# A change to a kernel

A Trainium2 kernel in raw Bass. Each change is traced through the code before it is run; then its result is given, and at the end why.

## The inputs

The reference program's inputs, by name, type and shape:

~~~text
x: float32 [2, 1024, 256]
ctx_768: float32 [2, 77, 192]
L0_attn_Wq: float32 [256, 256]
L0_attn_Wk: float32 [256, 256]
L0_attn_Wv: float32 [256, 256]
L0_attn_Wo: float32 [256, 256]
L0_attn_last_k_init: float32 [63, 16, 16]
L0_attn_last_v_init: float32 [63, 16, 16]
L0_xattn_w_q: float32 [256, 1024]
L0_xattn_w_k: float32 [192, 1024]
L0_xattn_w_v: float32 [192, 1024]
L0_xattn_w_out: float32 [1024, 256]
L0_xattn_b_out: float32 [256]
L0_ffn_shared_w1: float32 [256, 1024]
L0_ffn_shared_b1: float32 [1024]
L0_ffn_shared_w2: float32 [1024, 256]
L0_ffn_shared_b2: float32 [256]
L0_ffn_router_w: float32 [256, 8]
L0_ffn_router_b: float32 [8]
L0_ffn_exp_w1: float32 [8, 256, 1024]
L0_ffn_exp_b1: float32 [8, 1024]
L0_ffn_exp_w2: float32 [8, 1024, 256]
L0_ffn_exp_b2: float32 [8, 256]
~~~

## The kernel

This version passes the check below. Parts that the changes do not touch are left out, as marked.

~~~python
import numpy as np
import concourse.bass as bass
from concourse import mybir
from concourse.alu_op_type import AluOpType as ALU
ACT = mybir.ActivationFunctionType
AX = mybir.AxisListType
F32 = mybir.dt.float32
F32R = mybir.dt.float32r
BF16 = mybir.dt.bfloat16
I32 = mybir.dt.int32
U32 = mybir.dt.uint32
P = 128
EPS = 1e-5
MASKED = -1e30
CREDIT = 64
class Region:
    def __init__(self, nc, start, end):
        self.nc, self.at, self.end = nc, start, end
    def place(self, name, shape, dtype):
        size = int(np.prod(shape[1:])) * (2 if dtype == BF16 else 4)
        t = self.nc.alloc_sbuf_tensor_at(name, shape, dtype, offset=self.at)
        self.at += (size + 63) // 64 * 64
        assert self.at <= self.end, (name, self.at, self.end)
        return t
def sweep(eng, base, pairs, body, stages=3, beside=()):
    lag = stages // 2 * 2
    for k in range(lag):
        body(base + k, k % 2, [n <= k for n in range(stages)])
        if k < len(beside):
            beside[k]()
    with eng.Fori(lag // 2, pairs) as j:
        body(base + j * 2, 0, [True] * stages)
        body(base + j * 2 + 1, 1, [True] * stages)
    for k in range(stages - 1):
        body(base + pairs * 2 + k, k % 2, [n > k for n in range(stages)])
def decoder_layer(nc, x, ctx, wq, wk, wv, wo, last_k, last_v, xq, xk, xv, xo, xb,
                  sw1, sb1, sw2, sb2, rw, rb, ew1, eb1, ew2, eb2, out):
    B, L, D = x.shape
    TOK = B * L
    NT = TOK // P
    TB = L // P
    W1, H, DH = last_k.shape
    W = W1 + 1
    DC = D // P
    CK, CD = ctx.shape[1:]
    XA = xq.shape[1]
    XH = 16
    XD = XA // XH
    HP = XA // P
    FL = XH * CK
    FC = -(-FL // P)
    FLAST = FL - (FC - 1) * P
    E, _, FF = ew1.shape
    KF = FF // P
    BLOCKS = (2 * TOK) // P + E
    HROW = 32
    HG = H * HROW // P
    KW = P + W
    b1_rows = nc.dram_tensor("b1_rows", [3, E + 1, FF], BF16, kind="Internal").ap()
    b2_rows = nc.dram_tensor("b2_rows", [3, E + 2, D], BF16, kind="Internal").ap()
    slot_x = nc.dram_tensor("slot_x", [BLOCKS * P, D], F32, kind="Internal").ap()
    slot_y = nc.dram_tensor("slot_y", [BLOCKS * P, D], F32, kind="Internal").ap()
    xf = x.rearrange("b l d -> (b l) d").rearrange("(t p) d -> p t d", p=P)
    of = out.rearrange("b l d -> (b l) d").rearrange("(t p) d -> p t d", p=P)
# ... lines 65 to 67 left out
    X = keep.place("X", [P, NT, D], F32)
    ident = keep.place("ident", [P, P], F32)
    identb = keep.place("identb", [P, P], BF16)
    window = keep.place("window", [P, 2 * KW], BF16)
    ones = keep.place("ones", [P, P], F32)
    onesb = keep.place("onesb", [P, P], BF16)
    before = keep.place("before", [P, P], F32)
    rw_sb = keep.place("rw_sb", [P, DC, E], F32)
    rb_sb = keep.place("rb_sb", [1, E], F32)
# ... lines 77 to 84 left out
    PLACES = 3
    WN = 2 * KF * D
# ... lines 87 to 106 left out
    xn = reg.place("xn", [P, D], F32)
# ... lines 108 to 114 left out
    V = [reg.place(f"V{i}", [P, H, HROW], F32) for i in range(2)]
# ... lines 116 to 127 left out
    KB = reg.place("KB", [P, B, HP, 2 * CK], F32)
# ... lines 129 to 133 left out
    VZ = P + 2 * CK + P
    VB = reg.place("VB", [P, HP, B, VZ], F32)
# ... lines 136 to 147 left out
    XN3 = reg.place("XN3", [P, NT, D], F32)
    r3c = reg.at
    logits = reg.place("logits", [P, NT, E], F32)
    XN3c = reg.place("XN3c", [P, D], F32)
    xn2 = reg.place("xn2", [P, D], F32)
    xt2h = reg.place("xt2h", [P, DC, P], F32R)
    xt2l = reg.place("xt2l", [P, DC, P], F32R)
    negm2 = reg.place("negm2", [P, XH], F32)
    den2 = reg.place("den2", [P, 2, XH], F32)
    prob2 = [reg.place(f"prob2_{i}", [P, XH, CK], F32) for i in range(2)]
    pth = reg.place("pth", [P, FC, P], F32R)
    ptl = reg.place("ptl", [P, FC, P], F32R)
    x3t = reg.place("x3t", [P, DC, P], F32)
    stats2 = reg.place("stats2", [P, 16], F32)
    stats3 = reg.place("stats3", [P, 16], F32)
# ... lines 163 to 191 left out
    PQ = [nc.alloc_psum_tensor(f"PQ{i}", [P, 2, 512], F32) for i in range(4)]
    RT_SHIFTED, RT_SEL = 2, 10
# ... lines 194 to 197 left out
    def sem(name):
        sems[name] = nc.alloc_semaphore(name)
        return sems[name]
    def split_product(pe, o, left, right, start, stop):
        (lh, ll), (rh, rl) = left, right
        pe.matmul(o, lh, rh, start=start, stop=False)
        pe.matmul(o, lh, rl, start=False, stop=False)
        return pe.matmul(o, ll, rh, start=False, stop=stop)
    passed = sem("passed")
    def pass_waits(eng):
        eng.sem_inc(passed, 1)
    ld = {n: sem("ld_" + n) for n in ("x", "w4", "ctx", "last", "lastv", "xq", "xk", "xv", "xo", "bias",
                                      "small", "brow", "b1r")}
# ... lines 211 to 225 left out
    c_names = ("ln", "xn", "xT", "xh", "xl", "S", "max", "sub", "exp", "sum", "rd", "nrm", "pT", "ph", "pl", "o",
# ... lines 227 to 238 left out
    C = CREDIT
    block_ctx = nc.Block()
    block = block_ctx.__enter__()
    CH_WT, CH_WO, CH_CT, CH_KI, CH_WQ, CH_K, CH_V, CH_A, CH_VW = 0, 2, 3, 4, 5, 7, 9, 11, 19
    CHUNKS = 25
    HALF = FL // 2
    VW_CH = [(b, n) for b in range(B) for n in range(0, FC, 4)]
    def vw_rows(n):
        return P if n < FC - 1 else FLAST
    @block.sync
    def _(sp):
# ... lines 250 to 295 left out
        with sp.Fori(0, BLOCKS) as t:
            sp.dma_start(slot_tiles[bass.ds(t, 1)].rearrange("t p d -> p (t d)"), zeros[:, :]).then_inc(zeroed, 16)
        slot_out = slot_y.rearrange("(t p) d -> t p d", p=P)
        with sp.Fori(2 * NT, BLOCKS) as t:
            sp.dma_start(slot_out[bass.ds(t, 1)].rearrange("t p d -> p (t d)"), zeros[:, :]).then_inc(zeroed, 16)
        def raw_weights(e):
            sp.wait_ge(w_split, 2 * (e + 1))
            sp.dma_start(raw[:, 0:DC * FF].rearrange("p (c f) -> p c f", c=DC),
                         ew1[e].rearrange("(c p) f -> p c f", p=P)).then_inc(ld_raw, 16)
            sp.dma_start(raw[:, DC * FF:].rearrange("p (c n) -> p c n", c=KF),
                         ew2[e].rearrange("(c p) n -> p c n", p=P)).then_inc(ld_raw, 16)
        raw_weights(0)
        sp.wait_ge(c["lgc"], C + NT)
        sp.dma_start(b2r[:, :], b2_rows.rearrange("r e f -> r (e f)")).then_inc(ld["b1r"], 16)
        def load_shared(i, par):
            sp.wait_ge(f["xT"], C + i - 1)
            sp.dma_start(xf_sb[par][:, :], XN3[:, bass.ds(i, 1), :].rearrange("p t d -> p (t d)")).then_inc(f_x[par], 16)
        sp.wait_ge(c["x3c"], C + NT)
        with sp.Fori(0, NT // 2) as j:
            load_shared(j * 2, 0)
# ... lines 316 to 320 left out
        def slots(i, par, on):
            if on[0]:
                sp.wait_ge(f["xT"], C + i - 1)
                sp.dma_start(xf_sb[par][:, :], slot_tiles[bass.ds(i - NT, 1)].rearrange("t p d -> p (t d)")).then_inc(f_x[par], 16)
            if on[2]:
                sp.wait_ge(f["y"], C + i - 1)
                sp.dma_start(slot_out[bass.ds(i - 2 - NT, 1)].rearrange("t p d -> p (t d)"), y_sb[par][:, :]).then_inc(f_st[par], 16)
        sweep(sp, NT, pairs, slots)
        sp.wait_ge(g_done, 16 * NT)
    @block.gpsimd
    def _(pool):
# ... lines 332 to 334 left out
        def did(ins):
            nonlocal steps
            steps += 1
            ins.then_inc(made_steps, 1)
# ... lines 339 to 375 left out
        def step(ins):
            nonlocal bias_steps
            bias_steps += 1
            ins.then_inc(p_steps, 1)
            pool.wait_ge(p_steps, bias_steps)
# ... lines 381 to 395 left out
        pool.wait_ge(made, 3)
        def inverse_deviation(st, s, t):
            pool.wait_ge(s, C + t * 4 + 3)
            pool.tensor_tensor(st[:, 8:9], st[:, 7:8], minus_half[:, :], ALU.pow).then_inc(s, 1)
        with pool.Fori(0, NT) as t:
            inverse_deviation(stats, a["ln"], t)
        def split_weights(g):
            if g < PLACES:
                pool.wait_ge(ld_raw, 32 * (g + 1))
            else:
                pool.wait_ge(ld_raw_pool, 32 * (g - PLACES + 1))
            high, low = wts[:, g % PLACES, 0, :], wts[:, g % PLACES, 1, :]
            pool.tensor_copy(high, raw[:, :]).then_inc(w_split, 1)
            pool.wait_ge(w_split, 2 * g + 1)
            pool.tensor_tensor(low, raw[:, :], high.bitcast(F32), ALU.subtract).then_inc(w_split, 1)
        pool.wait_ge(a["x1"], C + NT)
        pool.wait_ge(ld_raw, 32)
        def cross(i, par, on):
            if on[3]:
                inverse_deviation(stats3, c["ln3"], i - 3)
            if on[0]:
                inverse_deviation(stats2, c["ln"], i)
            if on[1]:
                t = i - 1
                pool.wait_ge(c["xn"], C + t + 1)
                xt = X[:, bass.ds(t, 1), :].rearrange("p t d -> p (t d)")
                pool.tensor_tensor(xt, xt, b_out[:, :], ALU.add).then_inc(c["bo"], 1)
                part = bass.ds(t * (WN // NT), WN // NT)
                high, low = wts[:, 0, 0, part], wts[:, 0, 1, part]
                pool.tensor_copy(high, raw[:, part]).then_inc(c["wh"], 1)
                pool.wait_ge(c["wh"], C + t + 1)
                pool.tensor_tensor(low, raw[:, part], high.bitcast(F32), ALU.subtract).then_inc(c["wl"], 1)
            if on[1]:
                pool.wait_ge(c["rd"], C + t + 1)
                pr = prob2[1 - par][:, :, :]
                pool.tensor_tensor(pr, pr, den2[:, 1, :].unsqueeze(2).broadcast_to([P, XH, CK]), ALU.mult).then_inc(c["nrm"], 1)
        sweep(pool, 0, NT // 2, cross, 4)
        pool.wait_ge(c["wl"], C + NT)
        pool.sem_inc(w_split, 2)
        pool.wait_ge(c["x2"], C + NT)
        pool.wait_ge(c["lgc"], C + NT)
        pool.iota(iota8[:, :], pattern=[[1, E]], base=0, channel_multiplier=0,
                  allow_small_or_imprecise_dtypes=True).then_inc(rt_idx, 1)
        pool.wait_ge(rt_idx, 1)
        pool.iota(iotab[:, :], pattern=[[1, BLOCKS]], base=0, channel_multiplier=0,
                  allow_small_or_imprecise_dtypes=True).then_inc(rt_idx, 1)
        pool.wait_ge(rt_idx, 2)
        split_weights(1)
        pool.wait_ge(zeroed, 16 * (2 * BLOCKS - 2 * NT))
        pool.wait_ge(rt_done, 1)
        for t in range(NT):
            for k in range(2):
                pool.indirect_dma_start(slot_x, bass.IndirectOffsetOnAxis(dest[:, k, t:t + 1], 0),
                                        XN3[:, t, :], None).then_inc(scattered, 16)
        def load_weights(g):
            pool.wait_ge(w_split, 2 * g)
            pool.dma_start(raw[:, 0:DC * FF].rearrange("p (c f) -> p c f", c=DC),
                           ew1[g - 1].rearrange("(c p) f -> p c f", p=P)).then_inc(ld_raw_pool, 16)
            pool.dma_start(raw[:, DC * FF:].rearrange("p (c n) -> p c n", c=KF),
                           ew2[g - 1].rearrange("(c p) n -> p c n", p=P)).then_inc(ld_raw_pool, 16)
# ... lines 456 to 471 left out
        for t in range(NT):
            for k, y in enumerate((ya, yb)):
                pool.indirect_dma_start(y[:, t, :], None, slot_y,
                                        bass.IndirectOffsetOnAxis(dest[:, k, t:t + 1], 0)).then_inc(g_y[t], 16)
    self_qkv, self_s, self_t = PQ[0], PQ[1], PQ[2]
    self_o = PQ[3][:, 0, :].rearrange("p (g n) -> p g n", g=HG)
    self_m = PQ[3][:, 1, :]
    BANKS = ((PQ[0][:, 0, :], 0, 6), (PQ[0][:, 1, :], 6, 12), (PQ[1][:, 0, :], 12, XH))
    cross_x = PQ[1][:, 1, 0:D]
    cross_t = (PQ[2][:, 0, :], PQ[2][:, 1, :], PQ[3][:, 0, :])
    TCH = ((0, 4), (4, 8), (8, FC))
    cross_o = PQ[3][:, 1, 0:D]
    cross_l = PQ[1][:, 0, 512 - E:512]
    cross_x3 = PQ[3][:, 0, D:2 * D]
# ... lines 486 to 489 left out
    def tile_of(t):
        return X[:, bass.ds(t, 1), :].rearrange("p t d -> p (t d)")
    def sweep_self_attention(eng, body):
        for k in range(2):
            body(k, k, [n <= k for n in range(3)] + [True])
        for b in range(B):
            with eng.Fori(b * TB // 2 + 1, (b + 1) * TB // 2 - (b + 1) // B) as j:
                body(j * 2, 0, [True] * 4)
                body(j * 2 + 1, 1, [True] * 4)
            if b + 1 < B:
                for k in range(2):
                    body((b + 1) * TB + k, k, [True] * 4, b + 1)
        for k in range(2):
            body(NT - 2 + k, k, [True] * 3 + [k == 0])
        for k in range(2):
            body(NT + k, k, [n > k for n in range(3)] + [False])
    def before_of(stack):
        places = stack[:, :, :].rearrange("p c (n w) -> p c n w", w=W)
        return places[:, :, 0:4:3, :]
    def twice(keys):
        return keys.unsqueeze(2).broadcast_to([P, keys.shape[1], 2, W])
    def unit(i, par, on, w):
        return C + (i - 1) * 8 + w, on[1] if w >= 0 else on[2], 1 - par if w >= 0 else par
    @block.tensor
    def _(pe):
        def begins(n):
            if n >= 4:
                pe.wait_ge(p_act, n - 3)
                pe.wait_ge(p_dve, n - 3)
            return PQ[n % 4]
        pe.wait_ge(made_steps, 15)
        pe.wait_ge(ld["w4"], 64)
        for ch in range(DC):
# ... lines 523 to 529 left out
        ps = begins(CH_WO)
# ... lines 531 to 536 left out
        ps = begins(CH_CT)
# ... lines 538 to 543 left out
        ps = begins(CH_KI)
# ... lines 545 to 549 left out
        for ch in range(2):
# ... lines 551 to 581 left out
        for n, (b, c0) in enumerate(VW_CH):
            ps = begins(CH_VW + n)
            for ch in range(c0, min(c0 + 4, FC)):
                M = vw_rows(ch)
# ... lines 586 to 596 left out
        def self_attention(i, par, on, starts=0):
# ... lines 598 to 612 left out
            def transposed(w):
                n, is_on, _ = unit(i, par, on, w)
                if not is_on:
                    return
                pe.wait_ge(a["exp"], n + 1)
                pe.wait_ge(a[f"ev{w % 2}"], C + (i - 1) * 4 + w // 2)
                for k in range(3):
                    last = pe.transpose(self_t[:, w % 2, k * P:(k + 1) * P], prob[w % 4][:, k * P:(k + 1) * P], ident[:, :])
                last.then_inc(a["tr"], 1)
# ... lines 622 to 694 left out
        def cross(i, par, on):
            if on[1]:
                batch = bass.ds((i - 1) // TB, 1)
                pe.wait_ge(c["xh"], C + i)
                pe.wait_ge(c["xl"], C + i)
                for k, (ps, h0, h1) in enumerate(BANKS):
                    if k == 0:
                        pe.wait_ge(c["exp"], C + (i - 2) * 2 + 1)
                    else:
                        pe.wait_ge(c["sub"], C + (i - 2) * 2 + k)
                    if k == 2:
                        pe.wait_ge(c["lgc"], C + i - 3)
                    for ch in range(DC):
                        right = [m[:, batch, ch, h0 * CK:h1 * CK].rearrange("p b n -> p (b n)") for m in (Ah, Al)]
                        last = split_product(pe, ps[:, 0:(h1 - h0) * CK], (xt2h[:, ch, :], xt2l[:, ch, :]),
                                             right, ch == 0, ch == 1)
                    last.then_inc(c["S"], 1)
            if on[0]:
                pe.wait_ge(c["xn"], C + i + 1)
                pe.wait_ge(c["xl"], C + i)
                for ch in range(DC):
                    last = pe.transpose(cross_x[:, ch * P:(ch + 1) * P], xn2[:, ch * P:(ch + 1) * P], ident[:, :])
                last.then_inc(c["xT"], 1)
            if on[3]:
                pe.wait_ge(c["xn3"], C + i - 2)
                pe.wait_ge(c["pl"], C + (i - 2) * 3)
                for ch in range(DC):
                    last = pe.transpose(cross_x3[:, ch * P:(ch + 1) * P],
                                        XN3c[:, ch * P:(ch + 1) * P], ident[:, :])
                last.then_inc(c["x3T"], 1)
            if on[2]:
                pe.wait_ge(c["nrm"], C + i - 1)
                flat = prob2[par][:, :, :].rearrange("p h k -> p (h k)")
                for k, (c0, c1) in enumerate(TCH):
                    pe.wait_ge(c["pl"], C + (i - 3) * 3 + k + 1)
                    if k == 2 and on[3]:
                        pe.wait_ge(c["x3"], C + i - 2)
                    for n in range(c0, c1):
                        M = vw_rows(n)
                        last = pe.transpose(cross_t[k][0:M, (n - c0) * P:(n - c0 + 1) * P], flat[:, n * P:n * P + M], ident[:, :])
                    last.then_inc(c["pT"], 1)
            if on[3]:
                pe.wait_ge(c["x3"], C + i - 2)
                if on[1]:
                    pe.wait_ge(c["sub"], C + i * 2)
                pe.wait_ge(c["lgc"], C + i - 3)
                pe.matmul(cross_l, ones[0:1, :], rb_sb[:, :], start=True, stop=False)
                for ch in range(DC):
                    last = pe.matmul(cross_l, x3t[:, ch, :], rw_sb[:, ch, :], start=False, stop=ch == 1)
                last.then_inc(c["lg"], 1)
            if on[2]:
                batch = bass.ds((i - 2) // TB, 1)
                pe.wait_ge(c["x2"], C + i - 2)
                for k, (c0, c1) in enumerate(TCH):
                    pe.wait_ge(c["pl"], C + (i - 2) * 3 + k + 1)
                    for n in range(c0, c1):
                        M = vw_rows(n)
                        right = [m[0:M, batch, n, :].rearrange("p b d -> p (b d)") for m in (VWh, VWl)]
                        last = split_product(pe, cross_o, (pth[0:M, n, :], ptl[0:M, n, :]), right, n == 0, n == FC - 1)
                last.then_inc(c["o"], 1)
        pe.wait_ge(ld["small"], 48)
        sweep(pe, 0, NT // 2, cross, 4)
        pe.wait_ge(rt, RT_SEL)
        pe.matmul(rank_ps, before[:, :], sel.rearrange("p t e -> p (t e)"), start=True, stop=True).then_inc(rt_pe, 1)
        pe.matmul(total_ps, ones[:, :], sel.rearrange("p t e -> p (t e)"), start=True, stop=True).then_inc(rt_pe, 1)
        def experts(routed):
            def body(i, par, on):
                def weights_of(block, rows):
                    if not routed:
                        return (lambda part, lo, n: wts[:, 0, part, lo:lo + n]), (lambda n, at: rows[0:3, at:at + n])
                    width = FF if rows is b1r else D
                    at_block = bass.ds(block - NT, 1)
                    stage = pe.value_load(stage_of[0:1, at_block], min_val=1, max_val=E)
                    place = pe.value_load(place_of[0:1, at_block], min_val=0, max_val=PLACES - 1)
                    if rows is b1r:
                        pe.wait_ge(w_split, stage * 2 + 2)
                    return (lambda part, lo, n: wts[:, bass.ds(place, 1), part, lo:lo + n].rearrange("p o n -> p (o n)"),
                            lambda n, at: rows[0:3, bass.ds(stage * width + at, n)])
                if on[1]:
                    weight, bias = weights_of(i - 1, b1r)
                    pe.wait_ge(f["xh"], C + i)
                    pe.wait_ge(f["xl"], C + i)
                    pe.wait_ge(f["act"], C + i - 2)
                    ps = up_banks[1 - par]
                    for n in range(2):
                        pe.matmul(ps[:, n, :], onesb[0:3, :], bias(512, n * 512), start=True, stop=False)
                    for ch in range(DC):
                        for part in range(2):
                            for n in range(2):
                                pe.matmul(ps[:, n, :], fxh[:, ch, :], weight(part, ch * FF + n * 512, 512), start=False, stop=False)
                        for n in range(2):
                            last = pe.matmul(ps[:, n, :], fxl[:, ch, :], weight(0, ch * FF + n * 512, 512), start=False, stop=ch == 1)
                    last.then_inc(f["up"], 1)
                if on[0]:
                    pe.wait_ge(f_x[par], (i - par) * 8 + 16)
                    pe.wait_ge(f["xl"], C + i)
                    for ch in range(DC):
                        last = pe.transpose(ffn_x[:, ch * P:(ch + 1) * P], xf_sb[par][:, ch * P:(ch + 1) * P], ident[:, :])
                    last.then_inc(f["xT"], 1)
                if on[2]:
                    weight, bias = weights_of(i - 2, b2r)
                    pe.wait_ge(f["hl"], C + (i - 1) * 2)
                    pe.wait_ge(f["y"], C + i - 2)
                    pe.matmul(down_y, onesb[0:3, :], bias(D, 0), start=True, stop=False)
                    for k in range(KF):
                        last = split_product(pe, down_y, (hth[:, k, :], htl[:, k, :]),
                                             [weight(part, DC * FF + k * D, D) for part in range(2)], False, k == KF - 1)
                    last.then_inc(f["dn"], 1)
                if on[1]:
                    pe.wait_ge(f["act"], C + i)
                    pe.wait_ge(f["hl"], C + (i - 1) * 2)
                    for n in range(2):
                        for k in range(4):
                            last = pe.transpose(down_t[:, n, k * P:(k + 1) * P], hact[:, (4 * n + k) * P:(4 * n + k + 1) * P], ident[:, :])
                        last.then_inc(f["hT"], 1)
            return body
# ... lines 811 to 817 left out
    def _(act):
        def copy(o, i, scale=1.0):
            return nc.scalar.activation(o, i, ACT.Copy, scale=scale)
# ... lines 821 to 831 left out
        for ch in range(DC):
# ... lines 833 to 840 left out
        for ch in range(2):
# ... lines 842 to 862 left out
        for n, (b, c0) in enumerate(VW_CH):
# ... lines 864 to 874 left out
        def self_attention(i, par, on, starts=0):
            keys = self_qkv[:, 0, :].rearrange("p (c n) -> p c n", c=4)
            for u in range(8):
# ... lines 878 to 904 left out
                if on[0] and u == 5:
                    act.wait_ge(a["qT"], C + i + 1)
                    copy(qe[par][0:64, :, :].rearrange("p (a c) n -> p a (c n)", a=2), self_qkv[0:64, :, :]).then_inc(a["qE"], 1)
                if on[1]:
                    n, _, _ = unit(i, par, on, u)
                    act.wait_ge(a["max"], n + 1)
                    act.wait_ge(a["tr"], n - 3)
                    if u == 0:
                        act.wait_ge(a["rd"], C + i - 2)
                    for k in range(2):
                        h = 2 * u + k
                        last = nc.scalar.activation(prob[u % 4][:, k * KW:(k + 1) * KW], self_s[:, u % 2, k * KW:(k + 1) * KW],
                                                    ACT.Exp, bias=negm[:, 1 - par, h:h + 1], accum_out=den[:, 1 - par, h:h + 1])
                    last.then_inc(a["exp"], 1)
                if on[0] and u == 7:
                    act.wait_ge(a["kT"], C + i + 1)
                    copy(kst[par][:, 0:4, W:KW], keys).then_inc(a["kA"], 1)
        sweep_self_attention(act, self_attention)
        act.wait_ge(a["x1"], C + NT)
        def cross(i, par, on):
            if on[0]:
                act.wait_ge(c["xT"], C + i + 1)
                copy(xt2h[:, :, :], cross_x.rearrange("p (c n) -> p c n", c=DC)).then_inc(c["xh"], 1)
            if on[3]:
                act.wait_ge(c["x3T"], C + i - 2)
                copy(x3t[:, :, :], cross_x3.rearrange("p (c n) -> p c n", c=DC)).then_inc(c["x3"], 1)
            if on[2]:
                for k, (c0, c1) in enumerate(TCH):
                    act.wait_ge(c["pT"], C + (i - 2) * 3 + k + 1)
                    if k < 2:
                        last = copy(pth[:, c0:c1, :], cross_t[k].rearrange("p (a n) -> p a n", a=4))
                    else:
                        copy(pth[:, c0, :], cross_t[k][:, 0:P])
                        last = copy(pth[0:FLAST, c0 + 1, :], cross_t[k][0:FLAST, P:2 * P])
                    last.then_inc(c["ph"], 1)
            if on[1]:
                act.wait_ge(c["nrm"], C + i - 2)
                act.wait_ge(c["pT"], C + (i - 2) * 3)
                act.wait_ge(c["max"], C + (i - 1) * 3 + 1)
                ps, h0, h1 = BANKS[0]
                for h in range(h0, h1):
                    last = nc.scalar.activation(prob2[1 - par][:, h, :], ps[:, h * CK:(h + 1) * CK], ACT.Exp,
                                                bias=negm2[:, h:h + 1], accum_out=den2[:, 0, h:h + 1])
                last.then_inc(c["exp"], 1)
                act.wait_ge(c["sub"], C + i * 2)
                rest = prob2[1 - par][:, h1:XH, :]
                nc.scalar.activation(rest, rest, ACT.Exp).then_inc(c["exp"], 1)
        sweep(act, 0, NT // 2, cross, 4)
        act.wait_ge(rt, RT_SHIFTED)
        nc.scalar.activation(e8[1][:, :, :], e8[0][:, :, :], ACT.Exp).then_inc(rt_act, 1)
        def experts(routed):
            def body(i, par, on):
                if on[1]:
                    act.wait_ge(f["up"], C + i)
                    act.wait_ge(f["hT"], C + (i - 1) * 2)
                    nc.scalar.activation(hact[:, :].rearrange("p (a n) -> p a n", a=2), up_banks[1 - par][:, :, :], ACT.Gelu).then_inc(f["act"], 1)
                if on[0]:
                    act.wait_ge(f["xT"], C + i + 1)
                    copy(fxh[:, :, :], ffn_x.rearrange("p (c n) -> p c n", c=DC)).then_inc(f["xh"], 1)
                if on[2] and routed:
                    act.wait_ge(f["dn"], C + i - 1)
                    act.wait_ge(f_st[par], (i - par - 2 - NT) * 8 + C)
                    copy(y_sb[par][:, :], down_y).then_inc(f["y"], 1)
                if on[1]:
                    for n in range(2):
                        act.wait_ge(f["hT"], C + (i - 1) * 2 + n + 1)
                        copy(hth[:, 4 * n:4 * n + 4, :], down_t[:, n, :].rearrange("p (a n) -> p a n", a=4)).then_inc(f["hh"], 1)
            return body
        sweep(act, 0, NT // 2, experts(False))
# ... lines 974 to 980 left out
    def _(dve):
        def less_high(o, whole, high):
            return dve.tensor_tensor(o, whole, high.bitcast(F32), ALU.subtract)
# ... lines 984 to 990 left out
        for ch in range(DC):
# ... lines 992 to 1000 left out
        for ch in range(2):
# ... lines 1002 to 1024 left out
        for n, (b, c0) in enumerate(VW_CH):
# ... lines 1026 to 1034 left out
        def layer_norm_steps(o, tile, st, s, free):
            def moments(t):
                pass_waits(dve)
                dve.bn_stats(st[:, 0:6], tile(t)).then_inc(s, 1)
            def variance(t):
                dve.wait_ge(s, C + t * 4 + 1)
                pass_waits(dve)
                dve.bn_aggr(st[:, 6:8], st[:, 0:6]).then_inc(s, 1)
                dve.wait_ge(s, C + t * 4 + 2)
                dve.tensor_scalar(st[:, 7:8], st[:, 7:8], EPS, None, ALU.add).then_inc(s, 1)
            def normalized(t):
                dve.wait_ge(s, C + t * 4 + 4)
                dve.wait_ge(free, C + t)
                return dve.tensor_scalar(o, tile(t), st[:, 6:7], st[:, 8:9], ALU.subtract, ALU.mult)
            return moments, variance, normalized
        dve.wait_ge(p_pe, CHUNKS)
        dve.wait_ge(ld["x"], 16)
        moments, variance, normalized = layer_norm_steps(xn[:, :], tile_of, stats, a["ln"], a["xT"])
# ... lines 1053 to 1062 left out
        def self_attention(i, par, on, starts=0):
            keys = self_qkv[:, 1, :].rearrange("p (c n) -> p c n", c=4)
            for u in range(8):
# ... lines 1066 to 1080 left out
                    dve.tensor_tensor(o_sb[:, :, :], self_o, o_sb[:, :, :], ALU.mult).then_inc(a["on"], 1)
# ... lines 1082 to 1102 left out
                if on[1]:
                    n, _, _ = unit(i, par, on, u)
                    dve.wait_ge(a["S"], n + 1)
                    dve.tensor_reduce(negm[:, 1 - par, 2 * u:2 * u + 2], self_s[:, u % 2, 0:2 * KW].rearrange("p (n k) -> p n k", n=2),
                                      AX.X, ALU.max, negate=True).then_inc(a["max"], 1)
                if on[2] and u == 0:
                    dve.wait_ge(a["exp"], C + (i - 1) * 8)
                    dve.wait_ge(a["rT"], C + i - 2)
                    dve.reciprocal(den[:, par, :], den[:, par, :]).then_inc(a["rc"], 1)
                    dve.wait_ge(a["rc"], C + i - 1)
                    dve.tensor_copy(rden[:, :, :], den[:, par, :].unsqueeze(2).broadcast_to([P, H, HROW])).then_inc(a["rd"], 1)
                if on[2] and u == 6:
                    dve.wait_ge(a["op"], C + i - 1)
                    xt = tile_of(i - 2)
                    dve.tensor_tensor(xt, self_m[:, 0:D], xt, ALU.add).then_inc(a["x1"], 1)
                if on[0] and u == 7:
                    dve.wait_ge(a["kT"], C + i + 1)
# ... lines 1120 to 1122 left out
        dve.wait_ge(a["x1"], C + NT)
        dve.wait_ge(ld["small"], 48)
        def cross(i, par, on):
            if on[3]:
                t = i - 3
                dve.wait_ge(c["o"], C + t + 1)
                dve.wait_ge(c["bo"], C + t + 1)
                xt = tile_of(t)
                dve.tensor_tensor(xt, cross_o, xt, ALU.add).then_inc(c["x2"], 1)
                dve.wait_ge(c["x2"], C + t + 1)
                moments3(t)
                variance3(t)
            if on[0]:
                moments(i)
                variance(i)
            if on[3]:
                normalized3(t).then_inc(c["xn3"], 1)
            if on[0]:
                normalized(i).then_inc(c["xn"], 1)
            if on[3]:
                dve.wait_ge(c["xn3"], C + t + 1)
                dve.tensor_copy(XN3[:, bass.ds(t, 1), :].rearrange("p t d -> p (t d)"), XN3c[:, :]).then_inc(c["x3c"], 1)
            if on[1]:
                dve.wait_ge(c["exp"], C + (i - 1) * 2)
                for k, (ps, h0, h1) in enumerate(BANKS):
                    dve.wait_ge(c["S"], C + (i - 1) * 3 + k + 1)
                    dve.tensor_reduce(negm2[:, h0:h1], ps[:, 0:(h1 - h0) * CK].rearrange("p (h k) -> p h k", k=CK),
                                      AX.X, ALU.max, negate=True).then_inc(c["max"], 1)
                dve.wait_ge(c["max"], C + i * 3)
                dve.wait_ge(c["pT"], C + (i - 2) * 3)
                for ps, h0, h1 in BANKS[1:]:
                    dve.tensor_tensor(prob2[1 - par][:, h0:h1, :], ps[:, 0:(h1 - h0) * CK].rearrange("p (h k) -> p h k", k=CK),
                                      negm2[:, h0:h1].unsqueeze(2).broadcast_to([P, h1 - h0, CK]), ALU.add).then_inc(c["sub"], 1)
            if on[0]:
                dve.wait_ge(c["xh"], C + i + 1)
                less_high(xt2l[:, :, :], cross_x.rearrange("p (c n) -> p c n", c=DC), xt2h[:, :, :]).then_inc(c["xl"], 1)
            if on[2]:
                for k, (c0, c1) in enumerate(TCH):
                    dve.wait_ge(c["ph"], C + (i - 2) * 3 + k + 1)
                    if k < 2:
                        last = less_high(ptl[:, c0:c1, :], cross_t[k].rearrange("p (a n) -> p a n", a=4), pth[:, c0:c1, :])
                    else:
                        less_high(ptl[:, c0, :], cross_t[k][:, 0:P], pth[:, c0, :])
                        last = less_high(ptl[0:FLAST, c0 + 1, :], cross_t[k][0:FLAST, P:2 * P], pth[0:FLAST, c0 + 1, :])
                    last.then_inc(c["pl"], 1)
            if on[1]:
                dve.wait_ge(c["nrm"], C + i - 2)
                dve.wait_ge(c["exp"], C + i * 2)
                h1 = BANKS[0][2]
                dve.tensor_reduce(den2[:, 0, h1:XH], prob2[1 - par][:, h1:XH, :], AX.X, ALU.add).then_inc(c["sum"], 1)
                dve.wait_ge(c["sum"], C + i)
                dve.reciprocal(den2[:, 1, :], den2[:, 0, :]).then_inc(c["rd"], 1)
            if on[3]:
                dve.wait_ge(c["lg"], C + i - 2)
                dve.tensor_copy(logits[:, bass.ds(i - 3, 1), :].rearrange("p t e -> p (t e)"), cross_l).then_inc(c["lgc"], 1)
        moments, variance, normalized = layer_norm_steps(xn2[:, :], tile_of, stats2, c["ln"], c["xT"])
        moments3, variance3, normalized3 = layer_norm_steps(XN3c[:, :], tile_of, stats3, c["ln3"], c["x3T"])
        sweep(dve, 0, NT // 2, cross, 4)
        done = 0
        def route(ins):
            nonlocal done
            done += 1
            ins.then_inc(rt, 1)
            dve.wait_ge(rt, done)
        def over_experts(m):
            return m.unsqueeze(2).broadcast_to([P, NT, E])
        shifted, expd, hot0, hot1, sel_, dest8 = (m[:, :, :] for m in e8)
        peak, total, rtotal = (m[:, :] for m in s16[0:3])
        dve.wait_ge(c["lgc"], C + NT)
        route(dve.tensor_reduce(peak, logits[:, :, :], AX.X, ALU.max))
        route(dve.tensor_tensor(shifted, logits[:, :, :], over_experts(peak), ALU.subtract))
# ... lines 1194 to 1268 left out
        def experts(routed):
            def body(i, par, on):
                if on[0]:
                    dve.wait_ge(f["xh"], C + i + 1)
                    less_high(fxl[:, :, :], ffn_x.rearrange("p (c n) -> p c n", c=DC), fxh[:, :, :]).then_inc(f["xl"], 1)
                if on[2] and not routed:
                    dve.wait_ge(f["dn"], C + i - 1)
                    xt = tile_of(i - 2)
                    dve.tensor_tensor(xt, down_y, xt, ALU.add).then_inc(f["y"], 1)
                if on[1]:
                    for n in range(2):
                        dve.wait_ge(f["hh"], C + (i - 1) * 2 + n + 1)
                        less_high(htl[:, 4 * n:4 * n + 4, :], down_t[:, n, :].rearrange("p (a n) -> p a n", a=4),
                                  hth[:, 4 * n:4 * n + 4, :]).then_inc(f["hl"], 1)
            return body
# ... lines 1284 to 1293 left out
_INS = ['x', 'ctx_768', 'L0_attn_Wq', 'L0_attn_Wk', 'L0_attn_Wv', 'L0_attn_Wo', 'L0_attn_last_k_init',
# ... lines 1295 to 1298 left out
_OUTS = [((2, 1024, 256), 'float32')]
def kernel(**inputs):
# ... lines 1301 to 1306 left out
    for name in _INS:
        a = _np.ascontiguousarray(inputs[name])
        arrays[f"in_{name}_dram"] = a
        args.append(nc.dram_tensor(f"in_{name}_dram", a.shape, _mybir.dt.from_np(a.dtype), kind="ExternalInput").ap())
    for i, (shape, dtype) in enumerate(_OUTS):
        dt = _mybir.dt.from_np(_np.dtype(dtype))
        args.append(nc.dram_tensor(f"out_{i}_dram", shape, dt, kind="ExternalOutput").ap())
# ... lines 1314 to 1317 left out
~~~

## The check

Each version is built for the chip and then run in the instruction-level simulator with its race detector on. The run must end, and the outputs must be finite and agree with the reference within bounds. A version can fail by a data race, a semaphore race, a deadlock, NaN or inf, wrong values, a read of memory that it has not written, or a refusal by the build. The simulator fills memory that was never written with NaN and refuses most reads of bytes that still belong to an earlier tile. The race detector takes semaphore waits and drains, with what follows from them, as order. Queue order serves between TensorE's matmuls and transposes, except in the row-tile case below; on another engine it does not order a compute instruction's write after an earlier compute instruction's read, whatever the distance. It also counts as data races, when nothing orders them, two engines on one PSUM bank and 32-partition quadrant, reads included; two matmuls from different row tiles of one tiling mode into one bank and quadrant; and two Pool instructions in which different Q7 cores both read or both write the same 16 partitions, the cores being counted from each operand's start partition. A wait on an engine's compute instruction covers its earlier compute instructions. Most reads of SBUF or PSUM bytes last written under another tensor's name are refused, padding included.

## Change 1, to the kernel above

~~~diff
--- before.py
+++ after.py
@@ -223,7 +223,7 @@
     a = {n: sem("a_" + n) for n in a_names}
     a_vp = [sem("a_vp0"), sem("a_vp1")]
     a_k0 = sem("a_k0")
-    c_names = ("ln", "xn", "xT", "xh", "xl", "S", "max", "sub", "exp", "sum", "rd", "nrm", "pT", "ph", "pl", "o",
+    c_names = ("ln", "xn", "xT", "xh", "xl", "S", "max", "exp", "rd", "nrm", "pT", "ph", "pl", "o",
                "x2", "bo", "ln3", "xn3", "x3c", "x3T", "x3", "lg", "lgc", "wh", "wl")
     c = {n: sem("c_" + n) for n in c_names}
     rt, rt_act, rt_pe, rt_idx, rt_done = (sem(n) for n in ("rt", "rt_act", "rt_pe", "rt_idx", "rt_done"))
@@ -412,9 +412,9 @@
         pool.wait_ge(ld_raw, 32)
         def cross(i, par, on):
             if on[3]:
-                inverse_deviation(stats3, c["ln3"], i - 3)
-            if on[0]:
-                inverse_deviation(stats2, c["ln"], i)
+                pool.wait_ge(c["rd"], C + i - 2)
+                pr = prob2[1 - par][:, :, :]
+                pool.tensor_tensor(pr, pr, den2[:, 1, :].unsqueeze(2).broadcast_to([P, XH, CK]), ALU.mult).then_inc(c["nrm"], 1)
             if on[1]:
                 t = i - 1
                 pool.wait_ge(c["xn"], C + t + 1)
@@ -425,11 +425,11 @@
                 pool.tensor_copy(high, raw[:, part]).then_inc(c["wh"], 1)
                 pool.wait_ge(c["wh"], C + t + 1)
                 pool.tensor_tensor(low, raw[:, part], high.bitcast(F32), ALU.subtract).then_inc(c["wl"], 1)
-            if on[1]:
-                pool.wait_ge(c["rd"], C + t + 1)
-                pr = prob2[1 - par][:, :, :]
-                pool.tensor_tensor(pr, pr, den2[:, 1, :].unsqueeze(2).broadcast_to([P, XH, CK]), ALU.mult).then_inc(c["nrm"], 1)
-        sweep(pool, 0, NT // 2, cross, 4)
+            if on[0]:
+                inverse_deviation(stats2, c["ln"], i)
+            if on[4]:
+                inverse_deviation(stats3, c["ln3"], i - 4)
+        sweep(pool, 0, NT // 2, cross, 7)
         pool.wait_ge(c["wl"], C + NT)
         pool.sem_inc(w_split, 2)
         pool.wait_ge(c["x2"], C + NT)
@@ -481,8 +481,8 @@
     cross_t = (PQ[2][:, 0, :], PQ[2][:, 1, :], PQ[3][:, 0, :])
     TCH = ((0, 4), (4, 8), (8, FC))
     cross_o = PQ[3][:, 1, 0:D]
-    cross_l = PQ[1][:, 0, 512 - E:512]
-    cross_x3 = PQ[3][:, 0, D:2 * D]
+    cross_l = PQ[3][:, 1, 512 - E:512]
+    cross_x3 = PQ[1][:, 1, D:2 * D]
     up_banks = (PQ[0], PQ[3])
     down_t = PQ[1]
     down_y = PQ[2][:, 0, 0:D]
@@ -693,67 +693,61 @@
         sweep_self_attention(pe, self_attention)
         pe.wait_ge(a["x1"], C + NT)
         def cross(i, par, on):
-            if on[1]:
-                batch = bass.ds((i - 1) // TB, 1)
-                pe.wait_ge(c["xh"], C + i)
-                pe.wait_ge(c["xl"], C + i)
+            if on[2]:
+                batch = bass.ds((i - 2) // TB, 1)
+                pe.wait_ge(c["xh"], C + i - 1)
+                pe.wait_ge(c["xl"], C + i - 1)
                 for k, (ps, h0, h1) in enumerate(BANKS):
-                    if k == 0:
-                        pe.wait_ge(c["exp"], C + (i - 2) * 2 + 1)
-                    else:
-                        pe.wait_ge(c["sub"], C + (i - 2) * 2 + k)
-                    if k == 2:
-                        pe.wait_ge(c["lgc"], C + i - 3)
+                    pe.wait_ge(c["exp"], C + (i - 3) * 3 + k + 1)
                     for ch in range(DC):
                         right = [m[:, batch, ch, h0 * CK:h1 * CK].rearrange("p b n -> p (b n)") for m in (Ah, Al)]
                         last = split_product(pe, ps[:, 0:(h1 - h0) * CK], (xt2h[:, ch, :], xt2l[:, ch, :]),
                                              right, ch == 0, ch == 1)
                     last.then_inc(c["S"], 1)
-            if on[0]:
-                pe.wait_ge(c["xn"], C + i + 1)
-                pe.wait_ge(c["xl"], C + i)
+            if on[1]:
+                pe.wait_ge(c["xn"], C + i)
+                pe.wait_ge(c["xl"], C + i - 1)
+                pe.wait_ge(c["x3"], C + i - 5)
                 for ch in range(DC):
                     last = pe.transpose(cross_x[:, ch * P:(ch + 1) * P], xn2[:, ch * P:(ch + 1) * P], ident[:, :])
                 last.then_inc(c["xT"], 1)
-            if on[3]:
-                pe.wait_ge(c["xn3"], C + i - 2)
-                pe.wait_ge(c["pl"], C + (i - 2) * 3)
-                for ch in range(DC):
-                    last = pe.transpose(cross_x3[:, ch * P:(ch + 1) * P],
-                                        XN3c[:, ch * P:(ch + 1) * P], ident[:, :])
-                last.then_inc(c["x3T"], 1)
-            if on[2]:
-                pe.wait_ge(c["nrm"], C + i - 1)
-                flat = prob2[par][:, :, :].rearrange("p h k -> p (h k)")
+            if on[4]:
+                batch = bass.ds((i - 4) // TB, 1)
+                pe.wait_ge(c["x2"], C + i - 4)
+                pe.wait_ge(c["lgc"], C + i - 5)
                 for k, (c0, c1) in enumerate(TCH):
-                    pe.wait_ge(c["pl"], C + (i - 3) * 3 + k + 1)
-                    if k == 2 and on[3]:
-                        pe.wait_ge(c["x3"], C + i - 2)
-                    for n in range(c0, c1):
-                        M = vw_rows(n)
-                        last = pe.transpose(cross_t[k][0:M, (n - c0) * P:(n - c0 + 1) * P], flat[:, n * P:n * P + M], ident[:, :])
-                    last.then_inc(c["pT"], 1)
-            if on[3]:
-                pe.wait_ge(c["x3"], C + i - 2)
-                if on[1]:
-                    pe.wait_ge(c["sub"], C + i * 2)
-                pe.wait_ge(c["lgc"], C + i - 3)
-                pe.matmul(cross_l, ones[0:1, :], rb_sb[:, :], start=True, stop=False)
-                for ch in range(DC):
-                    last = pe.matmul(cross_l, x3t[:, ch, :], rw_sb[:, ch, :], start=False, stop=ch == 1)
-                last.then_inc(c["lg"], 1)
-            if on[2]:
-                batch = bass.ds((i - 2) // TB, 1)
-                pe.wait_ge(c["x2"], C + i - 2)
-                for k, (c0, c1) in enumerate(TCH):
-                    pe.wait_ge(c["pl"], C + (i - 2) * 3 + k + 1)
+                    pe.wait_ge(c["pl"], C + (i - 4) * 3 + k + 1)
                     for n in range(c0, c1):
                         M = vw_rows(n)
                         right = [m[0:M, batch, n, :].rearrange("p b d -> p (b d)") for m in (VWh, VWl)]
                         last = split_product(pe, cross_o, (pth[0:M, n, :], ptl[0:M, n, :]), right, n == 0, n == FC - 1)
                 last.then_inc(c["o"], 1)
-        pe.wait_ge(ld["small"], 48)
-        sweep(pe, 0, NT // 2, cross, 4)
+            if on[5]:
+                pe.wait_ge(c["xn3"], C + i - 4)
+                if on[1]:
+                    pe.wait_ge(c["xl"], C + i)
+                for ch in range(DC):
+                    last = pe.transpose(cross_x3[:, ch * P:(ch + 1) * P],
+                                        XN3c[:, ch * P:(ch + 1) * P], ident[:, :])
+                last.then_inc(c["x3T"], 1)
+            if on[3]:
+                pe.wait_ge(c["nrm"], C + i - 2)
+                flat = prob2[1 - par][:, :, :].rearrange("p h k -> p (h k)")
+                for k, (c0, c1) in enumerate(TCH):
+                    pe.wait_ge(c["pl"], C + (i - 4) * 3 + k + 1)
+                    for n in range(c0, c1):
+                        M = vw_rows(n)
+                        last = pe.transpose(cross_t[k][0:M, (n - c0) * P:(n - c0 + 1) * P], flat[:, n * P:n * P + M], ident[:, :])
+                    last.then_inc(c["pT"], 1)
+            if on[5]:
+                pe.wait_ge(c["x3"], C + i - 4)
+                if on[4]:
+                    pe.wait_ge(c["x2"], C + i - 3)
+                pe.matmul(cross_l, ones[0:1, :], rb_sb[:, :], start=True, stop=False)
+                for ch in range(DC):
+                    last = pe.matmul(cross_l, x3t[:, ch, :], rw_sb[:, ch, :], start=False, stop=ch == 1)
+                last.then_inc(c["lg"], 1)
+        sweep(pe, 0, NT // 2, cross, 7)
         pe.wait_ge(rt, RT_SEL)
         pe.matmul(rank_ps, before[:, :], sel.rearrange("p t e -> p (t e)"), start=True, stop=True).then_inc(rt_pe, 1)
         pe.matmul(total_ps, ones[:, :], sel.rearrange("p t e -> p (t e)"), start=True, stop=True).then_inc(rt_pe, 1)
@@ -922,34 +916,37 @@
         sweep_self_attention(act, self_attention)
         act.wait_ge(a["x1"], C + NT)
         def cross(i, par, on):
-            if on[0]:
-                act.wait_ge(c["xT"], C + i + 1)
-                copy(xt2h[:, :, :], cross_x.rearrange("p (c n) -> p c n", c=DC)).then_inc(c["xh"], 1)
+            if on[6]:
+                act.wait_ge(c["xn3"], C + i - 5)
+                copy(XN3[:, bass.ds(i - 6, 1), :].rearrange("p t d -> p (t d)"), XN3c[:, :]).then_inc(c["x3c"], 1)
+            if on[2]:
+                act.wait_ge(c["rd"], C + i - 2)
+                act.wait_ge(c["pT"], C + (i - 3) * 3)
+            for k, (ps, h0, h1) in enumerate(BANKS):
+                if on[2]:
+                    act.wait_ge(c["max"], C + (i - 2) * 3 + k + 1)
+                    for h in range(h0, h1):
+                        last = nc.scalar.activation(prob2[par][:, h, :], ps[:, (h - h0) * CK:(h - h0 + 1) * CK], ACT.Exp,
+                                                    bias=negm2[:, h:h + 1], accum_out=den2[:, 0, h:h + 1])
+                    last.then_inc(c["exp"], 1)
+                if on[1] and k == 0:
+                    act.wait_ge(c["xT"], C + i)
+                    act.wait_ge(c["S"], C + (i - 1) * 3)
+                    copy(xt2h[:, :, :], cross_x.rearrange("p (c n) -> p c n", c=DC)).then_inc(c["xh"], 1)
+            if on[5]:
+                act.wait_ge(c["x3T"], C + i - 4)
+                copy(x3t[:, :, :], cross_x3.rearrange("p (c n) -> p c n", c=DC)).then_inc(c["x3"], 1)
             if on[3]:
-                act.wait_ge(c["x3T"], C + i - 2)
-                copy(x3t[:, :, :], cross_x3.rearrange("p (c n) -> p c n", c=DC)).then_inc(c["x3"], 1)
-            if on[2]:
+                act.wait_ge(c["o"], C + i - 3)
                 for k, (c0, c1) in enumerate(TCH):
-                    act.wait_ge(c["pT"], C + (i - 2) * 3 + k + 1)
+                    act.wait_ge(c["pT"], C + (i - 3) * 3 + k + 1)
                     if k < 2:
                         last = copy(pth[:, c0:c1, :], cross_t[k].rearrange("p (a n) -> p a n", a=4))
                     else:
                         copy(pth[:, c0, :], cross_t[k][:, 0:P])
                         last = copy(pth[0:FLAST, c0 + 1, :], cross_t[k][0:FLAST, P:2 * P])
                     last.then_inc(c["ph"], 1)
-            if on[1]:
-                act.wait_ge(c["nrm"], C + i - 2)
-                act.wait_ge(c["pT"], C + (i - 2) * 3)
-                act.wait_ge(c["max"], C + (i - 1) * 3 + 1)
-                ps, h0, h1 = BANKS[0]
-                for h in range(h0, h1):
-                    last = nc.scalar.activation(prob2[1 - par][:, h, :], ps[:, h * CK:(h + 1) * CK], ACT.Exp,
-                                                bias=negm2[:, h:h + 1], accum_out=den2[:, 0, h:h + 1])
-                last.then_inc(c["exp"], 1)
-                act.wait_ge(c["sub"], C + i * 2)
-                rest = prob2[1 - par][:, h1:XH, :]
-                nc.scalar.activation(rest, rest, ACT.Exp).then_inc(c["exp"], 1)
-        sweep(act, 0, NT // 2, cross, 4)
+        sweep(act, 0, NT // 2, cross, 7)
         act.wait_ge(rt, RT_SHIFTED)
         nc.scalar.activation(e8[1][:, :, :], e8[0][:, :, :], ACT.Exp).then_inc(rt_act, 1)
         def experts(routed):
@@ -1123,8 +1120,45 @@
         dve.wait_ge(a["x1"], C + NT)
         dve.wait_ge(ld["small"], 48)
         def cross(i, par, on):
-            if on[3]:
-                t = i - 3
+            def low(k):
+                if not on[4]:
+                    return
+                dve.wait_ge(c["ph"], C + (i - 4) * 3 + k + 1)
+                c0, c1 = TCH[k]
+                if k < 2:
+                    last = less_high(ptl[:, c0:c1, :], cross_t[k].rearrange("p (a n) -> p a n", a=4), pth[:, c0:c1, :])
+                else:
+                    less_high(ptl[:, c0, :], cross_t[k][:, 0:P], pth[:, c0, :])
+                    last = less_high(ptl[0:FLAST, c0 + 1, :], cross_t[k][0:FLAST, P:2 * P], pth[0:FLAST, c0 + 1, :])
+                last.then_inc(c["pl"], 1)
+            def peak(k):
+                if not on[2]:
+                    return
+                ps, h0, h1 = BANKS[k]
+                dve.wait_ge(c["exp"], C + (i - 3) * 3 + k + 1)
+                dve.wait_ge(c["S"], C + (i - 2) * 3 + k + 1)
+                dve.tensor_reduce(negm2[:, h0:h1], ps[:, 0:(h1 - h0) * CK].rearrange("p (h k) -> p h k", k=CK),
+                                  AX.X, ALU.max, negate=True).then_inc(c["max"], 1)
+            if on[6]:
+                dve.wait_ge(c["lg"], C + i - 5)
+                dve.tensor_copy(logits[:, bass.ds(i - 6, 1), :].rearrange("p t e -> p (t e)"), cross_l).then_inc(c["lgc"], 1)
+            low(0)
+            low(1)
+            peak(0)
+            low(2)
+            peak(1)
+            peak(2)
+            if on[1]:
+                dve.wait_ge(c["xh"], C + i)
+                less_high(xt2l[:, :, :], cross_x.rearrange("p (c n) -> p c n", c=DC), xt2h[:, :, :]).then_inc(c["xl"], 1)
+            if on[5]:
+                dve.wait_ge(c["x3c"], C + i - 5)
+                normalized3(i - 5).then_inc(c["xn3"], 1)
+            if on[0]:
+                moments(i)
+                variance(i)
+            if on[4]:
+                t = i - 4
                 dve.wait_ge(c["o"], C + t + 1)
                 dve.wait_ge(c["bo"], C + t + 1)
                 xt = tile_of(t)
@@ -1132,52 +1166,15 @@
                 dve.wait_ge(c["x2"], C + t + 1)
                 moments3(t)
                 variance3(t)
-            if on[0]:
-                moments(i)
-                variance(i)
-            if on[3]:
-                normalized3(t).then_inc(c["xn3"], 1)
+            if on[2]:
+                dve.wait_ge(c["exp"], C + (i - 1) * 3)
+                dve.wait_ge(c["nrm"], C + i - 2)
+                dve.reciprocal(den2[:, 1, :], den2[:, 0, :]).then_inc(c["rd"], 1)
             if on[0]:
                 normalized(i).then_inc(c["xn"], 1)
-            if on[3]:
-                dve.wait_ge(c["xn3"], C + t + 1)
-                dve.tensor_copy(XN3[:, bass.ds(t, 1), :].rearrange("p t d -> p (t d)"), XN3c[:, :]).then_inc(c["x3c"], 1)
-            if on[1]:
-                dve.wait_ge(c["exp"], C + (i - 1) * 2)
-                for k, (ps, h0, h1) in enumerate(BANKS):
-                    dve.wait_ge(c["S"], C + (i - 1) * 3 + k + 1)
-                    dve.tensor_reduce(negm2[:, h0:h1], ps[:, 0:(h1 - h0) * CK].rearrange("p (h k) -> p h k", k=CK),
-                                      AX.X, ALU.max, negate=True).then_inc(c["max"], 1)
-                dve.wait_ge(c["max"], C + i * 3)
-                dve.wait_ge(c["pT"], C + (i - 2) * 3)
-                for ps, h0, h1 in BANKS[1:]:
-                    dve.tensor_tensor(prob2[1 - par][:, h0:h1, :], ps[:, 0:(h1 - h0) * CK].rearrange("p (h k) -> p h k", k=CK),
-                                      negm2[:, h0:h1].unsqueeze(2).broadcast_to([P, h1 - h0, CK]), ALU.add).then_inc(c["sub"], 1)
-            if on[0]:
-                dve.wait_ge(c["xh"], C + i + 1)
-                less_high(xt2l[:, :, :], cross_x.rearrange("p (c n) -> p c n", c=DC), xt2h[:, :, :]).then_inc(c["xl"], 1)
-            if on[2]:
-                for k, (c0, c1) in enumerate(TCH):
-                    dve.wait_ge(c["ph"], C + (i - 2) * 3 + k + 1)
-                    if k < 2:
-                        last = less_high(ptl[:, c0:c1, :], cross_t[k].rearrange("p (a n) -> p a n", a=4), pth[:, c0:c1, :])
-                    else:
-                        less_high(ptl[:, c0, :], cross_t[k][:, 0:P], pth[:, c0, :])
-                        last = less_high(ptl[0:FLAST, c0 + 1, :], cross_t[k][0:FLAST, P:2 * P], pth[0:FLAST, c0 + 1, :])
-                    last.then_inc(c["pl"], 1)
-            if on[1]:
-                dve.wait_ge(c["nrm"], C + i - 2)
-                dve.wait_ge(c["exp"], C + i * 2)
-                h1 = BANKS[0][2]
-                dve.tensor_reduce(den2[:, 0, h1:XH], prob2[1 - par][:, h1:XH, :], AX.X, ALU.add).then_inc(c["sum"], 1)
-                dve.wait_ge(c["sum"], C + i)
-                dve.reciprocal(den2[:, 1, :], den2[:, 0, :]).then_inc(c["rd"], 1)
-            if on[3]:
-                dve.wait_ge(c["lg"], C + i - 2)
-                dve.tensor_copy(logits[:, bass.ds(i - 3, 1), :].rearrange("p t e -> p (t e)"), cross_l).then_inc(c["lgc"], 1)
         moments, variance, normalized = layer_norm_steps(xn2[:, :], tile_of, stats2, c["ln"], c["xT"])
         moments3, variance3, normalized3 = layer_norm_steps(XN3c[:, :], tile_of, stats3, c["ln3"], c["x3T"])
-        sweep(dve, 0, NT // 2, cross, 4)
+        sweep(dve, 0, NT // 2, cross, 7)
         done = 0
         def route(ins):
             nonlocal done
~~~

### Trace

1. The hunks in the diff's order.
 - `c_names` drops `sub` and `sum`.
 - Pool `cross` does the `nrm` multiply at `on[3]`, `bo`/`wh`/`wl` at `on[1]`, `stats2` at `on[0]` and `stats3` at `on[4]`, over 7 stages.
 - `cross_l` moves to `PQ[3][:, 1, 512 - E:512]`, the bank of `cross_o`. `cross_x3` moves to `PQ[1][:, 1, D:2 * D]`, the bank of `cross_x`.
 - PE is reordered to S (tile i-2), xT (i-1), o (i-4), x3T (i-5), pT (i-3), lg (i-5). Its `ld["small"]` wait is gone.
 - ACT does all three exp banks from PSUM and takes over the XN3 copy with `x3c`.
 - DVE is reordered around `low` and `peak`. The `sub` and `sum` work is gone.

2. Sweep arithmetic. `lag = 7 // 2 * 2` = 6, so bodies 0..5 are the prologue, `Fori(3, 8)` gives i=6..15, and the tail gives 16..21. Stage n runs for i=n..15+n, sixteen tiles each. At i=21 only `on[6]` is on, with tile 15. The index `(i - 4) // TB` spans 0..1. Parity holds too: ACT writes `prob2[par]` for tile i-2, while Pool and PE use `prob2[1 - par]` for tile i-3.

3. S banks. PE waits `exp` at C+(i-3)*3+k+1. At i=2 that is C-2+k, at most C, so the credit meets it. At i=10, k=1 it is C+23, which is tile 7 bank 1. ACT's exp waits `max` for that bank, so DVE's reduction has also finished. Each S bank passes PE, DVE, ACT, then PE. `negm2` for bank k is rewritten only after the same `exp` count, so no race exists there. The slice `(h - h0) * CK` stays inside each bank.

4. `den2` and `prob2`. ACT waits `rd` C+i-2 (tile i-3), so the reciprocal has read `den2[:, 0]`. It waits `pT` C+(i-3)*3, so PE has finished tile i-4 in the same `prob2`. DVE's reciprocal waits `nrm` C+i-2 before rewriting `den2[:, 1]`, plus all three exps of tile i-2. The removed `sum` reduction is replaced by `accum_out` on all 16 heads.

5. `xt2h`, `xt2l`. ACT waits `S` C+(i-1)*3, meaning S of tile i-2 is complete, and that S had waited `xl`. DVE's write of `xt2l` follows `xh`. Both overwrites are ordered.

6. Shared bank `PQ[1][:, 1]`. Can a transpose hit a reader of the other half? PE xT waits `x3` C+i-5, ACT's read of tile i-6, and `xl` C+i-1. PE x3T waits `xl` C+i, after both ACT and DVE have read `cross_x`. From i=17 the guard `if on[1]` is off, but body 16 already waited C+16. `x3` of the previous tile was awaited before the previous `lg`. No two engines meet in the bank.

7. Shared bank `PQ[3][:, 1]`. The start of `o` clears the bank's bits and may meet DVE's read of `cross_l`. PE waits `lgc` C+i-5, which is tile i-6, DVE's first action in body i. Then `lg` waits `x2` C+i-3, so `cross_o` of tile i-4 has been read. At i=20 `on[4]` is off: does `lg` of tile 15 overwrite `cross_l` before tile 14 is copied? The `lgc` wait is absent there, yet x3T waits `xn3` C+16. That increment is on a DVE compute instruction issued after the copy of tile 14, and a wait on an engine's compute instruction covers its earlier compute instructions. The accumulation groups never overlap either, so the bit clearing described in the Trainium skill's PSUM page harms neither.

8. `cross_t`, `pth`, `ptl`. pT waits `pl` of tile i-4 per bank. ACT's `ph` waits `o` C+i-3 (tile i-4), freeing `pth`. DVE's `low` for tile i-4 follows `ph`, which followed `o` of tile i-5, freeing `ptl`. `x3t` is rewritten after `x3T` C+i-4, and PE issued the previous `lg` before that transpose.

9. LayerNorm scratch. `stats2` is rewritten in body i; normalized(i-1) was the last instruction of the preceding body. DVE waits `xh` C+i first, and that follows `xT`, which follows `xn`. For `stats3`, `normalized3(i - 5)` reads columns 6 and 8, then `variance3` writes 6:8 in the same body. The intervening wait on `x2` C+t+1 is on a later DVE instruction, so it covers the read. Pool's `pow` write waits on the third `ln3` increment. The increments from two engines on `ln` and `ln3` stay chained.

10. `XN3c`. `normalized3(t)` waits `x3T` C+t and `x3c` C+i-5 = C+t, so both PE and ACT have read the previous tile. ACT's copy waits `xn3` C+i-5. At i=6 these are C+1 and C+1, met in DVE body 5 and at ACT's first action in body 6.

11. Deadlock, middle trip i=10. DVE: `lgc` needs lg from PE body 9; low 0..2 need ACT body 9; peak 0..2 need S from PE body 10, which needs ACT body 9's exps. `xl` needs ACT's xh: exp0, then xT, whose `xn` C+10 is from DVE body 9. `normalized3(5)` needs Pool body 9. `x2` needs o, which needs low. `rd` needs exps of tile 8 and Pool's `nrm` C+8, whose `rd` C+8 is from DVE body 9. `normalized` needs Pool's `stats2`, behind `xn` C+10. Pool's last item follows DVE's `variance3`. PE's tail needs `x2` and ACT's x3. Every edge points backwards. In the prologue, negative offsets are met by credit; in the tail, no wait asks for more than 16 tiles' counts.

12. Removed wait `ld["small"]` on PE. `rb_sb` and `rw_sb` are read by `lg`, after `x3`, `x3T` and `xn3`; DVE waited `ld["small"]` 48 before its sweep. Ordered transitively. The new ACT copy reads and writes SBUF fp32, which is legal.

13. Readers of XN3. SP waits `x3c` C+NT. Pool's scatter waits `rt_done`. DVE itself only waited `x3c` C+15, so tile 15 rests on DVE having waited `rt_act`, whose ACT instruction follows the copy. `expd` needs that wait, but its place before `rt_done` is in left-out lines (1194 to 1268).

14. After `lgc` C+NT, SP loads `b2r` and Pool writes `iota8`, `iotab` and `wts` place 1. The last ACT read of `XN3c` (tile 15, body 21) is not behind `lgc`: `lg` needs only ACT body 20. A race would need one of those targets to share bytes with `XN3c`; the placements are left out, so no fault is shown.

15. Weighing. Every printed bank and buffer handover closes, and the wait graph has no cycle. The riskiest new access is `lg` into the bank of `cross_o`, closed by `pe.wait_ge(c["x2"], C + i - 3)` and the `xn3` wait. What remains is a possible data race at the end of the sweep through unseen placement. The forecast is a pass.

Verdict before the run: it passes the check (chance of passing: 72 in 100).

### Result

The version failed with a data race.

~~~text
RaceCondition: Single-core race (core 0)
WRITE(b2r_135) without proper synchronization with prior op READ(XN3c_121) which is Activation instruction #864, but this WRITE is only synchronized with Activation instructions through #863. The current op is SDMA packets on HWDGE queue of SP (qSPDynamicHW) engines 0,1,2 (#106 on engine 0).
Prior Instruction I-6836 : ACT Activation wait:S[c_xn3]>=80 out=[dt.float32@XN3_119_set+3840:[[4096, 128], [1, 256]]] in=[dt.float32@XN3c_121_set:[[256, 128], [1, 256]], 0, 1, 0] func=ActivationFunctionType.Copy  update:S[c_x3c]++1
Current Instruction I-307 :  SP DMACopy wait:S[c_lgc]>=80 out=[dt.bfloat16@b2r_135_set:[[2560, 3], [1, 2560]]] in=[dt.bfloat16@b2_rows_set:[[2560, 3], [1, 2560]]] queue=qSPDynamicHW mode=Copy oob_is_err=True cce_op=AluOpType.bypass single_packet=False ant_dge_precooked=True  update:S[ld_b1r]+=16
~~~

## Trying a fix

Step 14 found this. The message's ACT #864 is tile 15's `XN3c` read, and SP's `S[c_lgc]>=80` covers ACT only through #863. A repair can supply `x3c` at 80 (C + NT). Pool and DVE also start new writes behind `lgc` alone, so both need it too.

~~~diff
--- before.py
+++ after.py
@@ -307,4 +307,5 @@
         raw_weights(0)
         sp.wait_ge(c["lgc"], C + NT)
+        sp.wait_ge(c["x3c"], C + NT)
         sp.dma_start(b2r[:, :], b2_rows.rearrange("r e f -> r (e f)")).then_inc(ld["b1r"], 16)
         def load_shared(i, par):
@@ -435,4 +436,5 @@
         pool.wait_ge(c["x2"], C + NT)
         pool.wait_ge(c["lgc"], C + NT)
+        pool.wait_ge(c["x3c"], C + NT)
         pool.iota(iota8[:, :], pattern=[[1, E]], base=0, channel_multiplier=0,
                   allow_small_or_imprecise_dtypes=True).then_inc(rt_idx, 1)
@@ -1187,4 +1189,5 @@
         peak, total, rtotal = (m[:, :] for m in s16[0:3])
         dve.wait_ge(c["lgc"], C + NT)
+        dve.wait_ge(c["x3c"], C + NT)
         route(dve.tensor_reduce(peak, logits[:, :, :], AX.X, ALU.max))
         route(dve.tensor_tensor(shifted, logits[:, :, :], over_experts(peak), ALU.subtract))
~~~

The sixteenth `x3c` increment belongs to the `XN3c` read itself, so each patched engine starts its later writes after it. The old `lgc` waits stay for the other buffers. ACT's copy needs only `xn3` from DVE body 20, so no cycle arises, and the count of 80 is reached exactly. No space changes. The remaining risk is a second race after the sweep, in left-out placement or expert lines, that this stop hid; a pass is likely. Chance of passing: 86 in 100.

The patched version passed the check.

The run confirms the missing order before the `b2r` load; the patched version was not run on a chip. The patch cures that fault and keeps the copy on ACT. It gives up any overlap of that copy with SP's, Pool's and DVE's next work. Pool does not write behind `lgc` alone: it also waits `c["x2"]`, a DVE count. That both "need it too" guesses at left-out placement, and no run tested those hunks alone.

## Why change 1 failed

The deciding rule, from the check, is that a wait on an engine's compute instruction covers that instruction and the engine's earlier compute instructions, not its later ones. The last `lg` waits `x3` from ACT body 20, and the copy is ACT's next instruction, so no count behind `lgc` includes it.

In the kernel before the change, DVE issued the `x3c` copy ahead of the `lgc` copy in the same body, so `lgc` at C + NT covered it.

A chip has no such order either: the overview page of the Trainium skill says the engines run in parallel and synchronize only through semaphores. `lg`, the copy of `logits` and the load's own start still lie between `x3` and the write, so a wrong value there is possible rather than certain (not run).

The trace in hindsight. Step 14 found the exact hole, "`lg` needs only ACT body 20", and named `b2r` as a target, then set it aside with "no fault is shown". Step 15 went on to say "Every printed bank and buffer handover closes", which step 14 leaves open.

The placement of `b2r` is indeed unprinted, but the printed code pointed at reuse. The `b2r` load takes nothing from `logits`, so its wait on `lgc` likely serves only to free scratch of the cross phase, and `XN3c` is placed with that scratch, just after `r3c = reg.at` and `logits`.

Step 14 also left out DVE's own `route` writes after `lgc`. Step 13 had noticed that DVE had waited `x3c` only to C+15, but considered `XN3` alone and not the source `XN3c`. The patched version adds the wait there too.

To carry over. When an instruction moves to another engine, list every wait elsewhere that covered it only through a later increment on its old engine. Check the last trip against each write that reuses its source or destination.
